# A change to a kernel

A Trainium2 kernel in raw Bass. Each change is traced through the code before it is run; then its result is given, and at the end why.

## The inputs

The reference program's inputs, by name, type and shape:

~~~text
x: float32 [12500, 256]
src: int32 [212500]
dst: int32 [212500]
edge_type_8: int32 [212500]
edge_weight: float32 [212500]
L0_gnn_weight: float32 [8, 8192]
L0_ffn_attention_mask: float32 [8, 1, 1, 512]
L0_ffn_wr: float32 [256, 1]
L0_ffn_br: float32 [1]
L0_ffn_w1: float32 [256, 1024]
L0_ffn_b1: float32 [1024]
L0_ffn_w2: float32 [1024, 256]
L0_ffn_b2: float32 [256]
L1_gnn_W: float32 [256, 256]
L1_gnn_att_src: float32 [4, 64]
L1_gnn_att_dst: float32 [4, 64]
L1_gnn_bias: float32 [256]
L1_ffn_Wg: float32 [256, 8]
L1_ffn_bg: float32 [8]
L1_ffn_W1: float32 [8, 256, 512]
L1_ffn_b1: float32 [8, 512]
L1_ffn_W2: float32 [8, 512, 256]
L1_ffn_b2: float32 [8, 256]
~~~

## The kernel

This version passes the check below. Parts that the changes do not touch are left out, as marked.

~~~python
from contextlib import ExitStack
import concourse.bass as bass
from concourse import mybir
F32 = mybir.dt.float32
I32 = mybir.dt.int32
ALU = mybir.AluOpType
ACT = mybir.ActivationFunctionType
AX = mybir.AxisListType
ds = bass.ds
P = 128
N = 12500
E = 212500
D = 256
HALVES = D // P
R = 8
# ... lines 16 to 18 left out
HEADS, CH = 4, 64
# ... lines 20 to 22 left out
ROW = -(-(-(-E // P)) // P) * P
CHUNKS = ROW
SPAN = 2
WIDE = SPAN * P
SPANS = CHUNKS // SPAN
# ... lines 28 to 31 left out
U = 16
GRP = 4
ITER = CHUNKS // U
SELS = 4
PICKS = 8
# ... lines 37 to 39 left out
RING = 7
EXT = D + 2 * HEADS
# ... lines 42 to 48 stand in the diff
        step(2 * i, i, 0, 2)
        step(2 * i + 1, i, 1, 2)
# ... lines 51 to 55 left out
def wait_past(eng, semaphore, n):
    if not isinstance(n, int) or n > 0:
        eng.wait_ge(semaphore, n)
def gnn_kernel(nc, a, out):
# ... lines 60 to 65 left out
    xp_table = dram("xp_table", [NP, EXT])
# ... lines 67 to 69 left out
    edge_rows = dram("edge_rows", [CHUNKS, 5, P])
    whole_rows = dram("whole_rows", [BATCHES, HEADS * BATCH])
    tail_rows = dram("tail_rows", [CHUNKS + 1, HEADS])
    with ctx:
# ... lines 74 to 81 left out
        def at(stack, name, shape, dt=F32):
            return stack.enter_context(nc.sbuf_tensor(name, shape, dt))
        def bank(stack, name, *shape, banks=1):
            t = stack.enter_context(nc.psum_tensor(name, [P, 512 * banks], F32))
            size = 1
            for n in shape:
                size *= n
            view = t[:, 0:size]
            return view.rearrange("p (a b) -> p a b", a=shape[0]) if len(shape) == 2 else view
# ... lines 91 to 115 left out
        with ExitStack() as st:
# ... lines 117 to 124 left out
            rows = at(st, "s1_rows", [P, 2, R, D])
            psT = [bank(st, f"s1_psT{b}", HALVES, P) for b in range(2)]
            psO = [bank(st, f"s1_psO{k}", R * P, banks=2) for k in range(HALVES)]
# ... lines 128 to 130 left out
            product = [sem(f"s1_product{k}") for k in range(HALVES)]
# ... lines 132 to 135 left out
            with nc.Block() as block:
# ... lines 137 to 156 left out
                def _(v):
                    def norm(t, i, b):
# ... lines 159 to 161 left out
                        v.sem_inc(stats_seen, 1)
# ... lines 163 to 166 left out
                    def evict(t, i, b):
                        v.wait_ge(product[0], t + 1)
                        wait_past(v, stored[b], 16 * i)
                        v.tensor_copy(rows[:, b, :, 0:P], psO[0][:, :].rearrange("p (r o) -> p r o", r=R)).then_inc(evicted[0], 1)
# ... lines 171 to 178 left out
                def _(act):
                    def copy_hT(t, b):
                        act.wait_ge(turned, t + 1)
                        act.activation(hT[:, b, :, :], psT[b][:, :, :], ACT.Copy).then_inc(hT_ready, 1)
                    def step(t, i, b, left):
                        if left:
                            wait_past(act, product[1], t)
                            copy_hT(t + 1, 1 - b)
                        act.wait_ge(product[1], t + 1)
# ... lines 188 to 197 left out
                def _(pe):
                    def turn(t, b):
                        pe.wait_ge(normed, t + 1)
                        for k in range(HALVES):
                            mm = pe.transpose(psT[b][:, k, :], h[:, b, k * P:(k + 1) * P], ident[:, :])
                        mm.then_inc(turned, 1)
                    def step(t, i, b, left):
                        pe.wait_ge(hT_ready, t + 1)
                        for k in range(HALVES):
# ... lines 207 to 209 left out
                            for c in range(R * P // 512):
                                mm = pe.matmul(psO[k][:, c * 512:(c + 1) * 512], hT[:, b, k, :],
# ... lines 212 to 217 left out
        def aggregate(name, table, sums, index, local, first, scale):
            with ExitStack() as st:
                rows = at(st, f"{name}_rows", [P, U, D])
                staged = at(st, f"{name}_staged", [P, U], I32)
                pick = at(st, f"{name}_pick", [P, PICKS, WIDE])
                part = [bank(st, f"{name}_part{k}", HALVES, 512, banks=HALVES)[:, :, 0:WIDE] for k in range(SELS)]
                idx_taken, idx_ready, idx_seen = sem(f"{name}_idx_taken"), sem(f"{name}_idx_ready"), sem(f"{name}_idx_seen")
                gathered = [sem(f"{name}_gathered{s}") for s in range(U)]
                picked, product, added, cleared = sem(f"{name}_picked"), sem(f"{name}_product"), sem(f"{name}_added"), sem(f"{name}_cleared")
                GROUPS = U // GRP
                with nc.Block() as block:
# ... lines 229 to 258 left out
                    def _(pe):
                        pe.sem_inc(product, 1)
                        with pe.Fori(0, ITER) as i:
                            for s in range(U):
# ... lines 263 to 267 left out
                                for k in range(HALVES):
                                    mm = pe.matmul(part[s // SPAN % SELS][:, k, :], rows[:, s, k * P:(k + 1) * P], pick[:, s % PICKS, :],
# ... lines 270 to 272 left out
                    def _(v):
# ... lines 274 to 276 left out
                        def add(d, w, at_node):
                            v.wait_ge(product, d * SPAN + 1)
                            v.wait_ge(added, d + 3)
                            v.tensor_tensor(sums[:, :, ds(at_node, WIDE)], sums[:, :, ds(at_node, WIDE)],
                                            part[(w - 1) % SELS][:, :, :], ALU.add).then_inc(added, 1)
# ... lines 282 to 296 left out
                        at_node = v.value_load(first[0:1, SPANS // 2:SPANS // 2 + 1], min_val=0, max_val=N)
                        add(SPANS, 0, at_node)
        def pair_up(v, first, alone, done):
            lower, upper = alone[:, 0:SPANS:2], alone[:, 1:SPANS:2]
# ... lines 301 to 306 left out
        with ExitStack() as st:
            first = at(st, "s2_first", [1, SPANS // 2 + 1], I32)
# ... lines 309 to 338 left out
        with ExitStack() as st:
# ... lines 340 to 370 left out
            with nc.Block() as block:
# ... lines 372 to 403 left out
                def _(act):
# ... lines 405 to 413 left out
                    def step(t, i, b, left):
# ... lines 415 to 417 left out
                        for k in range(2):
                            act.wait_ge(up_done[k], t + 1)
                            for c in range(4):
                                g = act.activation(hid[:, b, 4 * k + c, :], psG[k][:, c, :], ACT.Gelu_apprx_tanh,
                                                   bias=b1[:, 4 * k + c:4 * k + c + 1])
# ... lines 423 to 431 left out
                def _(pe):
                    def unturn(t, b):
                        pe.wait_ge(held, t + 1)
                        for k in range(HALVES):
                            mm = pe.transpose(psX[b][:, k * P:(k + 1) * P], fixed[:, b, k, :], ident[:, :])
                        mm.then_inc(unturned, 1)
                    def turn(t, b):
                        pe.wait_ge(normed, t + 1)
                        for k in range(HALVES):
                            mm = pe.transpose(psH[:, k, :], h[:, b, k * P:(k + 1) * P], ident[:, :])
                        mm.then_inc(turned, 1)
                    def step(t, i, b, left):
# ... lines 444 to 447 left out
                        for k in range(2):
                            wait_past(pe, active[k], t)
                            for c in range(4):
                                for half in range(HALVES):
                                    mm = pe.matmul(psG[k][:, c, :], w1[:, half, (4 * k + c) * P:(4 * k + c + 1) * P],
# ... lines 453 to 457 left out
                        for k in range(2):
                            pe.wait_ge(active[k], t + 1)
                            for c in range(4 * k, 4 * k + 4):
                                mm = pe.matmul(psY, hid[:, b, c, :], w2[:, c, :], start=(c == 0), stop=(c == H0 // P - 1))
# ... lines 462 to 497 left out
        with ExitStack() as st:
# ... lines 499 to 514 left out
            psU = bank(st, "s4_psU", NT)
            psA = bank(st, "s4_psA", NT)
# ... lines 517 to 519 left out
            with nc.Block() as block:
                @block.sync
                def _(sp):
                    sp.dma_start(br[:, :], a["br"].broadcast_to([P, 1])).then_inc(br_in, 16)
# ... lines 524 to 596 left out
        with ExitStack() as st:
            wp = at(st, "s5_wp", [P, HALVES, EXT])
# ... lines 599 to 608 left out
            xp = at(st, "s5_xp", [P, 2, EXT])
            psH = [bank(st, f"s5_psH{b}", HALVES, P) for b in range(2)]
            psP = [bank(st, f"s5_psP{b}", EXT) for b in range(2)]
            w_in, w_done, mid_in = sem("s5_w_in"), sem("s5_w_done"), [sem(f"s5_mid_in{b}") for b in range(2)]
            x2_done, stats_done, stats_seen, moments, rstd_step = sem("s5_x2_done"), sem("s5_stats"), sem("s5_stats_seen"), sem("s5_moments"), sem("s5_rstd_step")
            normed, turned, hT_ready, product = sem("s5_normed"), sem("s5_turned"), sem("s5_hT_ready"), sem("s5_product")
            xp_done = sem("s5_xp_done")
            x2_out, xp_out = ([sem(f"s5_{n}_out{b}") for b in range(2)] for n in ("x2", "xp"))
            with nc.Block() as block:
                @block.sync
                def _(sp):
# ... lines 620 to 629 left out
                    sp.dma_start(att[:, :, :], a["att"].broadcast_to([P, 2 * D]).rearrange("p (s c) -> p s c", s=2)).then_inc(w_in, 16)
# ... lines 631 to 642 left out
                def _(act):
                    def copy_hT(t, b):
                        act.wait_ge(turned, t + 1)
                        act.activation(hT[:, b, :, :], psH[b], ACT.Copy).then_inc(hT_ready, 1)
                    def step(t, i, b, left):
                        if left:
# ... lines 649 to 658 stand in the diff
                    for b in range(2):
                        act.wait_ge(xp_out[b], 16 * PAIRS)
                @block.tensor
                def _(pe):
                    def turn(t, b):
                        pe.wait_ge(normed, t + 1)
                        for k in range(HALVES):
                            mm = pe.transpose(psH[b][:, k, :], h[:, b, k * P:(k + 1) * P], ident[:, :])
                        mm.then_inc(turned, 1)
                    def step(t, i, b, left):
# ... lines 669 to 675 stand in the diff
                    pe.wait_ge(w_done, 2)
                    turn(0, 0)
                    by_tiles(pe, step)
                @block.vector
                def _(v):
# ... lines 681 to 685 left out
                    def moment(t, b):
# ... lines 687 to 689 left out
                        v.sem_inc(stats_seen, 1)
# ... lines 691 to 703 left out
                    v.tensor_tensor(terms[:, :, :, :], wp[:, :, 0:D].unsqueeze(2).broadcast_to([P, HALVES, 2, D]),
                                    att[:, :, :].unsqueeze(1).broadcast_to([P, HALVES, 2, D]), ALU.mult).then_inc(w_done, 1)
                    v.wait_ge(w_done, 1)
                    v.tensor_reduce(wp[:, :, D:EXT], terms[:, :, :, :].rearrange("p k s (h c) -> p k (s h) c", h=HEADS),
                                    AX.X, ALU.add).then_inc(w_done, 1)
                    by_tiles(v, step)
        end_stage()
        sums = at(ctx, "sums8", [P, HALVES, NP + P])
        edge_info = ExitStack()
        local = at(edge_info, "s7_local", [P, CHUNKS])
        first = at(edge_info, "s7_first", [1, CHUNKS // 2 + 1], I32)
        joins = at(edge_info, "s7_joins", [P, 3, BATCHES])
        apart_rows = at(edge_info, "s7_apart_rows", [BATCHES, BATCH])
        in_batch = at(edge_info, "s7_in_batch", [P, BATCH])
        of_head = at(edge_info, "s7_of_head", [P, P])
        begins = at(edge_info, "s7_begins", [P, 2])
        LATER, FIRST, WHOLE = range(3)
        with ExitStack() as st:
# ... lines 722 to 725 left out
            chunk_ends = at(st, "s7_chunk_ends", [P, CHUNKS], I32)
            chunk_first = at(st, "s7_chunk_first", [P, CHUNKS], I32)
            alone = at(st, "s7_alone", [1, CHUNKS], I32)
# ... lines 729 to 741 left out
            by_head = at(st, "s7_by_head", [BATCHES, 4, HEADS, BATCH])
            line_i = at(st, "s7_line_i", [P, 1], I32)
            part_i = at(st, "s7_part_i", [P, 2], I32)
            part = at(st, "s7_part", [P, 2])
            col_i = at(st, "s7_col_i", [P, P], I32)
            col_h = at(st, "s7_col_h", [P, P])
            psB = [bank(st, f"s7_psB{k}", P) for k in range(2)]
            psS = bank(st, "s7_psS", 1)
            psJ = bank(st, "s7_psJ", 3, BATCHES)
# ... lines 751 to 755 left out
            last_at = (P - 1) * CHUNKS
            with nc.Block() as block:
                @block.sync
                def _(sp):
# ... lines 760 to 764 left out
                    sp.dma_start(chunk_first[:, :], a["dst_chunk"][0:1, :].broadcast_to([P, CHUNKS])).then_inc(chunks_in, 16)
                    sp.dma_start(alone[:, :], a["dst_chunk"][0:1, :]).then_inc(chunks_in, 16)
                    sp.dma_start(head_ends[:, :], ends_flat[0:CHUNKS].rearrange("(b s) -> b s", s=BATCH)).then_inc(chunks_in, 16)
                    sp.dma_start(tail_ends[:, :], ends_flat[last_at:last_at + CHUNKS].rearrange("(b s) -> b s", s=BATCH)).then_inc(chunks_in, 16)
                    sp.dma_start(tail_before[:, :], ends_flat[last_at - 1:last_at - 1 + CHUNKS].rearrange("(b s) -> b s", s=BATCH)).then_inc(chunks_in, 16)
# ... lines 770 to 779 left out
                def _(pe):
# ... lines 781 to 786 left out
                    for j in range(3):
                        mm = pe.transpose(psJ[:, j, :], by_head[:, j, :, :].rearrange("b h s -> b (h s)"), ident[0:BATCHES, 0:BATCHES])
                    mm.then_inc(joins_turned, 1)
                @block.vector
                def _(v):
                    count = [0]
                    def then(ins):
                        count[0] += 1
                        ins.then_inc(step_done, 1)
                        v.wait_ge(step_done, count[0])
# ... lines 797 to 816 left out
                    then(v.scalar_tensor_tensor(out=loops[:, :], in0=loops[:, :], scalar=1.0, in1=loop[:, :],
                                                op0=ALU.is_equal, op1=ALU.mult))
                    v.tensor_scalar(edges[:, :, TIMES, :], tiled(loops), 1.0, None, ALU.add).then_inc(edges_made, 1)
                    v.wait_ge(chunks_in, 96)
                    v.tensor_tensor(local[:, :], chunk_first[:, :], chunk_ends[:, :], ALU.subtract)
                    upper = first[:, 1:CHUNKS // 2 + 1]
                    then(v.memset(first[:, 0:1], 0))
                    then(v.tensor_scalar(upper, alone[:, 1:CHUNKS:2], 16, None, ALU.logical_shift_left))
                    then(v.tensor_tensor(upper, upper, alone[:, 0:CHUNKS:2], ALU.bitwise_or))
                    v.wait_ge(made7, 2)
                    then(v.tensor_scalar(part_i[:, 0:1], line_i[:, :], BATCH - 1, None, ALU.bitwise_and))
                    then(v.tensor_scalar(part_i[:, 1:2], line_i[:, :], BATCH.bit_length() - 1, None, ALU.logical_shift_right))
                    then(v.tensor_copy(part[:, :], part_i[:, :]))
                    then(v.tensor_scalar(col_i[:, :], col_i[:, :], BATCH.bit_length() - 1, None, ALU.logical_shift_right))
                    then(v.tensor_copy(col_h[:, :], col_i[:, :]))
                    then(v.tensor_scalar(in_batch[:, :], window[:, 0:BATCH], part[:, 0:1], None, ALU.is_equal))
                    then(v.tensor_scalar(of_head[:, :], col_h[:, :], part[:, 1:2], None, ALU.is_equal))
                    then(v.tensor_scalar(begins[:, 0:1], part[:, 0:1], 0.0, None, ALU.is_equal))
                    then(v.tensor_scalar(begins[:, 1:2], part[:, 0:1], 0.0, None, ALU.is_gt))
# ... lines 836 to 840 left out
                    def each_head(t):
                        return t[:, :].unsqueeze(1).broadcast_to([BATCHES, HEADS, BATCH])
# ... lines 843 to 845 left out
                    then(v.tensor_copy(by_head[:, FIRST, :, 0:1], apart_rows[:, 0:1].unsqueeze(1).broadcast_to([BATCHES, HEADS, 1])))
# ... lines 847 to 851 left out
        with ExitStack() as st:
            rows = at(st, "s8_rows", [P, 2 * BATCH, EXT])
# ... lines 854 to 858 left out
            tails_by_head = at(st, "s8_tails_by_head", [BATCHES, 2, P])
            logits_now = at(st, "s8_logits_now", [P, 2, HEADS, BATCH])
# ... lines 861 to 867 stand in the diff
            score = at(st, "s8_score", [P, P + 1])
            top = at(st, "s8_top", [P, P])
# ... lines 870 to 876 left out
            sum_carried = at(st, "s8_sum_carried", [P, 1])
            fades = at(st, "s8_fades", [P, 2])
            top_row = at(st, "s8_top_row", [1, P + BATCH])
            sum_row = at(st, "s8_sum_row", [1, P + BATCH])
            fade_row = at(st, "s8_fade_row", [1, P])
            part = [bank(st, f"s8_part{k}", HALVES, P) for k in range(4)]
            psL = bank(st, "s8_psL", 2, P)
            psR = bank(st, "s8_psR", 2, P)
            psC = bank(st, "s8_psC", 2, 2)
            psW = bank(st, "s8_psW", P + BATCH)
            TOPS, SUMS = 0, 1
# ... lines 888 to 892 left out
            cleared = sem("s8_cleared")
            rows_scaled, apart_done, picked, product, added = (sem(f"s8_{n}") for n in ("rows_scaled", "apart_done", "picked", "product", "added"))
# ... lines 895 to 902 left out
            with nc.Block() as block:
                @block.sync
                def _(sp):
                    def load_index(n, b):
                        sp.dma_start(index[:, b, :], a["src_chunk"][:, ds(n * BATCH, BATCH)]).then_inc(index_in[b], 16)
                    def load_edges(n, b):
                        for h in range(HEADS):
# ... lines 910 to 923 left out
                    sp.dma_start(tail_rows[1:CHUNKS + 1, :].rearrange("(q j) h -> q j h", q=P), rows[:, BATCH:BATCH + KR, D + HEADS:EXT]).then_inc(tails_out, 16)
                    sp.dma_start(tail_rows[0:1, :], rows[0:1, BATCH, D + HEADS:EXT]).then_inc(tails_out, 16)
                    sp.wait_ge(tails_out, 32)
                    sp.dma_start(tails[:, 1, :], tail_rows[1:CHUNKS + 1, :].rearrange("(b s) h -> b (s h)", s=BATCH)).then_inc(tails_in, 16)
                    sp.dma_start(tails[:, 0, :], tail_rows[0:CHUNKS, :].rearrange("(b s) h -> b (s h)", s=BATCH)).then_inc(tails_in, 16)
# ... lines 929 to 932 left out
                def _(pool):
                    def gather(s, b):
                        pool.indirect_dma_start(out=rows[:, b * BATCH + s, :], out_offset=None, in_=xp_table[:, :],
                                                in_offset=bass.IndirectOffsetOnAxis(ap=index[:, b, s:s + 1], axis=0)).then_inc(gathered[b], 16)
# ... lines 937 to 943 stand in the diff
                    pool.wait_ge(tail_index_in, 16)
                    for j in range(KR):
                        pool.indirect_dma_start(out=rows[:, BATCH + j, :], out_offset=None, in_=xp_table[:, :],
# ... lines 947 to 956 left out
                        gathers(i, 1)
                @block.scalar
                def _(act):
                    def matrices(m, half, reused=True):
                        if reused:
                            act.wait_ge(product, m * GRP - 2)
                        act.sem_inc(pick_go, 1)
                        for j in range(GRP):
                            act.activation(apart[:, half * GRP + j, :], window[:, 0:P], ACT.Abs,
                                           bias=local[:, ds(m * GRP + j, 1)]).then_inc(apart_done, 1)
                        act.wait_ge(apart_done, m * GRP + GRP)
                        act.activation(pick[:, half * GRP:(half + 1) * GRP, :], apart[:, half * GRP:(half + 1) * GRP, :],
                                       ACT.Relu, bias=ones[:, 0:1], scale=-1.0).then_inc(picked, 1)
                    def take_logits(i, b):
                        act.wait_ge(gathered[b], LANDED * i + LANDED)
                        act.activation(logits_now[:, :, :, :], rows[:, b * BATCH:(b + 1) * BATCH, D:EXT].rearrange("p s (k h) -> p k h s", k=2),
                                       ACT.Copy).then_inc(logits_taken, 1)
                    def exponents(n):
                        act.wait_ge(below_top, 2 * n + 2)
                        act.sem_inc(exp_go, 1)
                        act.activation(weight[:, :], score[:, :], ACT.Exp).then_inc(exp_done, 1)
                    def keep_shares(n, b):
                        act.wait_ge(shares_turned, n + 1)
                        act.activation(share[:, b, :], psW[:, 0:P], ACT.Copy).then_inc(share_ready, 1)
                        act.activation(old_share[:, b, :], psW[:, P:P + BATCH], ACT.Copy).then_inc(share_ready, 1)
                    def body(i, b, more=True, most=True):
                        n = 2 * i + b
                        for g in range(BATCH // GRP):
                            if most or g < BATCH // GRP - 2:
                                matrices(n * (BATCH // GRP) + g + 2, g % 2)
# ... lines 987 to 1003 left out
                def _(pe):
                    def turn_logits(n):
                        pe.wait_ge(logits_taken, n + 1)
                        for k in range(2):
                            mm = pe.transpose(psL[:, k, :], logits_now[:, k, :, :].rearrange("p h s -> p (h s)"), ident[:, :])
                        mm.then_inc(logits_turned, 1)
# ... lines 1010 to 1012 left out
                    def return_top(n):
                        pe.wait_ge(top_row_done, n + 1)
                        pe.sem_inc(return_go, 1)
# ... lines 1016 to 1022 left out
                    def return_sum(n):
                        pe.wait_ge(sum_row_done, n + 1)
                        pe.sem_inc(return_go, 1)
                        pe.transpose(psC[:, SUMS, 0:1], sum_row[0:1, 0:P], ident[0:1, 0:1])
                        pe.transpose(psC[:, SUMS, 1:2], sum_row[0:1, BATCH:BATCH + P], ident[0:1, 0:1]).then_inc(sum_returned, 1)
                    def turn_shares(n):
                        pe.wait_ge(shared, n + 1)
# ... lines 1030 to 1049 stand in the diff
                                turn_top(n + 1)
                            if more and s == 17:
                                return_top(n + 1)
                            if more and s == 22:
                                turn_sum(n + 1)
                            if more and s == 24:
                                return_sum(n + 1)
                            if more and s == 28:
                                turn_shares(n + 1)
                    pe.sem_inc(product, 2)
                    pe.wait_ge(tails_cut, 2)
                    for k in range(2):
                        mm = pe.transpose(psL[:, k, 0:BATCHES], tails_by_head[:, k, :], ident[0:BATCHES, 0:BATCHES])
                    mm.then_inc(tails_turned, 1)
                    pe.wait_ge(borders_made, 2)
# ... lines 1065 to 1076 left out
                def _(v):
# ... lines 1078 to 1157 left out
                    def shares(n):
                        v.wait_ge(inverse, n + 1)
# ... lines 1160 to 1172 stand in the diff
                                                   skip_runtime_bounds_check_because="a destination, at most N")
                                for at_node in (both & 0xffff, both >> 16)]
                    def add(c, at_node, s, b):
                        v.wait_ge(product, c + 3)
                        v.wait_ge(added, c + 5)
                        v.scalar_tensor_tensor(out=sums[:, :, ds(at_node, P)], in0=sums[:, :, ds(at_node, P)], scalar=old_share[:, b, s:s + 1],
                                               in1=part[s % 4], op0=ALU.mult, op1=ALU.add).then_inc(added, 1)
# ... lines 1180 to 1186 stand in the diff
                                if s == 13:
                                    border_logits(n + 1)
# ... lines 1189 to 1207 left out
                                if s == 28:
                                    shares(n + 1)
                                    old_shares(n + 1)
                            if s % 2 == 0:
                                at_node = nodes(n * (BATCH // 2) + s // 2)
                            add(n * BATCH + s - 2, at_node[s % 2], (s - 2) % BATCH, b if s >= 2 else 1 - b)
                            if more:
                                if s == 12:
                                    own_logits(i + b, 1 - b)
                                if s == 13:
                                    logits_ahead(n + 1, 1 - b)
# ... lines 1219 to 1231 left out
                                if s == 26:
                                    running_sums(n + 1, 1 - b)
                                if s == 27:
                                    inverses(n + 1)
                    v.memset(sums[:, :, :], 0.0).then_inc(cleared, 1)
                    v.memset(part[2][:, :, :], 0.0).then_inc(cleared, 1)
                    v.memset(part[3][:, :, :], 0.0).then_inc(cleared, 1)
                    v.memset(old_share[:, 1, :], 0.0).then_inc(cleared, 1)
                    v.memset(top_row[:, :], 0.0).then_inc(cleared, 1)
                    v.memset(sum_row[:, :], 0.0).then_inc(cleared, 1)
                    v.memset(psC[:, TOPS, :], -BIG).then_inc(cleared, 1)
                    v.memset(psC[:, SUMS, :], 0.0).then_inc(cleared, 1)
                    v.sem_inc(added, 3)
                    v.wait_ge(tails_in, 32)
                    v.tensor_tensor(tails_by_head[:, 0, :].rearrange("b (h s) -> b h s", h=HEADS), tails[:, 0, :].rearrange("b (s h) -> b h s", h=HEADS),
                                    apart_rows[:, :].unsqueeze(1).broadcast_to([BATCHES, HEADS, BATCH]), ALU.add).then_inc(tails_cut, 1)
                    v.tensor_copy(tails_by_head[:, 1, :].rearrange("b (h s) -> b h s", h=HEADS),
                                  tails[:, 1, :].rearrange("b (s h) -> b h s", h=HEADS)).then_inc(tails_cut, 1)
# ... lines 1250 to 1253 left out
                    v.wait_ge(cleared, 8)
# ... lines 1255 to 1279 left out
                    with v.Fori(0, BATCHES // 2 - 1) as i:
                        body(i, 0)
                        body(i, 1)
                    body(BATCHES // 2 - 1, 0)
                    body(BATCHES // 2 - 1, 1, more=False)
                    at_node = nodes(CHUNKS // 2)
                    for s in range(2):
                        add(CHUNKS - 2 + s, at_node[s], BATCH - 2 + s, 1)
        edge_info.close()
        end_stage()
        w1_b1 = at(ctx, "exp_w1_b1", [P, X, HALVES * H1 + H1 // P])
        w2 = at(ctx, "exp_w2", [P, X, H1 // P * D])
        b2 = at(ctx, "exp_b2", [P, X, D])
# ... lines 1293 to 1301 left out
        with ExitStack() as st:
            wg = at(st, "s9_wg", [P, HALVES, X])
            bg = at(st, "s9_bg", [P, X])
            bias = at(st, "s9_bias", [P, D])
# ... lines 1306 to 1308 left out
            part = at(st, "s9_part", [P, 2, D])
# ... lines 1310 to 1331 left out
            psX = [bank(st, f"s9_psX{b}", D) for b in range(2)]
            psC = [bank(st, f"s9_psC{b}", 2 * X) for b in range(2)]
            psH = [bank(st, f"s9_psH{b}", HALVES, P) for b in range(2)]
            psR = [bank(st, f"s9_psR{b}", X) for b in range(2)]
            w_in, x_in, x3_out = sem("s9_w_in"), [sem(f"s9_x_in{b}") for b in range(2)], [sem(f"s9_x3_out{b}") for b in range(2)]
            held_go, held, unturned, z_done, below_done, exp_done = (sem(f"s9_{n}") for n in ("held_go", "held", "unturned", "z_done", "below_done", "exp_done"))
# ... lines 1338 to 1344 left out
            with nc.Block() as block:
                @block.sync
                def _(sp):
# ... lines 1348 to 1357 left out
                    sp.dma_start(bias[:, :], a["att_bias"].broadcast_to([P, D])).then_inc(w_in, 16)
                    sp.dma_start(wg[:, :, :], a["gate_w"]).then_inc(w_in, 16)
                    sp.dma_start(bg[:, :], a["gate_b"].broadcast_to([P, X])).then_inc(w_in, 16)
                    sp.dma_start(w1_b1[:, :, :], a["exp_w1_b1"]).then_inc(exp_in, 16)
                    sp.dma_start(w2[:, :, :], a["exp_w2"]).then_inc(exp_in, 16)
                    sp.dma_start(b2[:, :, :].rearrange("p x d -> p (x d)"), a["exp_b2"].broadcast_to([P, X * D])).then_inc(exp_in, 16)
# ... lines 1364 to 1367 left out
                def _(pool):
# ... lines 1369 to 1377 left out
                    def order(t, b):
                        pool.wait_ge(compared, 2 * t + 2)
                        pool.sem_inc(order_go, 1)
# ... lines 1381 to 1383 left out
                    def scatter(t, b):
                        pool.wait_ge(moved_done, 2 * t + 2)
                        pool.sem_inc(scatter_go, 1)
# ... lines 1387 to 1402 left out
                def _(act):
                    def hold(t, b):
                        act.sem_inc(held_go, 1)
                        act.activation(fixed[:, b, :, :], sums[:, :, ds(t * P, P)], ACT.Copy).then_inc(held, 1)
                    def exp_below(t, b):
                        act.wait_ge(z_done, t + 1)
                        wait_past(act, x3_done, t - 1)
                        act.activation(below[:, b, :], z[:, b, :], ACT.Relu, scale=-1.0).then_inc(below_done, 1)
                        act.wait_ge(below_done, t + 1)
                        act.activation(below[:, b, :], below[:, b, :], ACT.Exp, scale=-1.0).then_inc(exp_done, 1)
                    def step(t, i, b, left):
# ... lines 1414 to 1420 left out
                        act.activation(hT[:, b, :, :], psH[b], ACT.Copy).then_inc(hT_ready, 1)
                        act.wait_ge(normed, t + 1)
                        act.wait_ge(held, t + 1)
                        act.sem_inc(kept_go, 1)
                        act.activation(sums[:, :, ds(t * P, P)], h[:, b, :].rearrange("p (k c) -> p k c", k=HALVES), ACT.Copy).then_inc(kept, 1)
                        if not isinstance(t, int) or t > 3:
                            move(t - 4, i - 2, b)
                    def move(t, i, b):
# ... lines 1429 to 1431 left out
                        act.sem_inc(kept_go, 1)
                        act.activation(staged[:, b, :], slots[:, ds(t, 1), :].rearrange("p o j -> p (o j)"), ACT.Copy).then_inc(moved_done, 1)
                        act.activation(moved[:, b, :].rearrange("p (k c) -> p k c", k=HALVES), sums[:, :, ds(t * P, P)], ACT.Copy).then_inc(moved_done, 1)
# ... lines 1435 to 1441 left out
                def _(pe):
                    def unturn(t, b):
                        pe.wait_ge(held, t + 1)
                        for k in range(HALVES):
                            mm = pe.transpose(psX[b][:, k * P:(k + 1) * P], fixed[:, b, k, :], ident[:, :])
                        mm.then_inc(unturned, 1)
# ... lines 1448 to 1451 left out
                    def step(t, i, b, left):
                        if left == 2:
                            pe.wait_ge(z_done, t + 1)
# ... lines 1455 to 1457 left out
                        for k in range(HALVES):
                            mm = pe.transpose(psH[b][:, k, :], h[:, b, k * P:(k + 1) * P], ident[:, :])
                        mm.then_inc(turned, 1)
                        pe.wait_ge(hT_ready, t + 1)
                        wait_past(pe, gated, t - 1)
                        for k in range(HALVES):
                            mm = pe.matmul(psR[b], hT[:, b, k, :], wg[:, k, :], start=(k == 0), stop=(k == HALVES - 1))
                        mm.then_inc(scored, 1)
# ... lines 1466 to 1473 left out
                    number(NT - 1, (NT - 1) % 2)
                @block.vector
# ... lines 1476 to 1484 stand in the diff
                        v.scalar_tensor_tensor(out=part[:, b, :], in0=z[:, b, :], scalar=0.0, in1=x2[:, b, :],
                                               op0=ALU.max, op1=ALU.add).then_inc(part_done, 1)
                    def residual(t, i, b):
# ... lines 1488 to 1490 left out
                        v.scalar_tensor_tensor(out=x3[:, b, :], in0=below[:, b, :], scalar=-1.0, in1=part[:, b, :],
# ... lines 1492 to 1495 left out
                    def moment(t, b):
                        v.wait_ge(stats_done, t + 1)
                        v.sem_inc(stats_seen, 1)
# ... lines 1499 to 1508 left out
                    def compare(t, b):
                        v.wait_ge(gated, t + 1)
                        other = gate[:, b, :].unsqueeze(1).broadcast_to([P, X, X])
                        own = gate[:, b, :].unsqueeze(2).broadcast_to([P, X, X])
                        v.tensor_tensor(ties[:, b, :, :], other, own, ALU.is_equal).then_inc(compared, 1)
                        v.tensor_tensor(wins[:, b, :, :], other, own, ALU.is_gt).then_inc(compared, 1)
                    def choose(t, b):
                        v.wait_ge(ordered, 2 * t + 2)
                        v.sem_inc(rank_go, 1)
# ... lines 1518 to 1538 left out
                    def note(t, b):
                        v.wait_ge(place_step, 5 * t + 5)
                        v.sem_inc(noted_go, 1)
                        v.tensor_copy(slots[:, ds(t, 1), 1], second[:, b, :])
                        v.tensor_tensor(slots[:, ds(t, 1), 0], both[:, b, :], second[:, b, :], ALU.subtract).then_inc(placed, 1)
                    def step(t, i, b, left):
                        one, two, three, four = (True,) * 4 if not isinstance(t, int) else (t > 0, t > 1, t > 2, t > 3)
                        if left:
                            total(t + 1, i + b, 1 - b)
                        if four:
# ... lines 1549 to 1601 left out
        with ExitStack() as st:
# ... lines 1603 to 1618 left out
            with nc.Block() as block:
                @block.sync
                def _(sp):
                    sp.wait_ge(zero_made, 1)
                    sp.dma_start(exp_rows[X * CAP:X * CAP + X * P, :].rearrange("(k p) d -> p k d", p=P),
                                 zeros[:, :].unsqueeze(1).broadcast_to([P, X, D])).then_inc(left_over_out, 16)
# ... lines 1625 to 1638 left out
                    def then(ins):
                        steps[0] += 1
                        ins.then_inc(step_done, 1)
                        v.wait_ge(step_done, steps[0])
# ... lines 1643 to 1671 left out
        with ExitStack() as st:
            rows = at(st, "s11_rows", [P, 2, D])
# ... lines 1674 to 1687 left out
            with nc.Block() as block:
# ... lines 1689 to 1709 left out
                def _(act):
# ... lines 1711 to 1719 left out
                    def gelu(t, b):
                        act.wait_ge(up_done, t + 1)
                        wait_past(act, down_done, t - 1)
                        for c in range(H1 // P):
                            g = act.activation(hid[:, b, c, :], psG[b][:, c, :], ACT.Gelu,
                                               bias=w1_now[:, b, HALVES * H1 + c:HALVES * H1 + c + 1])
# ... lines 1726 to 1739 left out
                def _(pe):
                    def turn(t, i, b):
                        pe.wait_ge(rows_in[b], 16 * i + 16)
                        wait_past(pe, hT_ready, t - 1)
                        for k in range(HALVES):
                            mm = pe.transpose(psH[b][:, k, :], rows[:, b, k * P:(k + 1) * P], ident[:, :])
# ... lines 1746 to 1923 left out
~~~

## The check

Each version is built for the chip and then run in the instruction-level simulator with its race detector on. The run must end, and the outputs must be finite and agree with the reference within bounds. A version can fail by a data race, a semaphore race, a deadlock, NaN or inf, wrong values, a read of memory that it has not written, or a refusal by the build. The simulator fills memory that was never written with NaN and refuses most reads of bytes that still belong to an earlier tile.

## Change 1, to the kernel above

~~~diff
--- before.py
+++ after.py
@@ -42,7 +42,6 @@
 BATCH = 32
 BATCHES = CHUNKS // BATCH
 LANDED = 16 * BATCH
-SCALED = 4
 CUT, GOES, BACK, NEW, TIMES = range(5)
 def by_tiles(eng, step, pairs=PAIRS, peel=1):
     for i in range(peel):
@@ -649,10 +648,8 @@
                             copy_hT(t + 1, 1 - b)
                         act.wait_ge(product, t + 1)
                         wait_past(act, xp_out[b], 16 * i)
-                        act.activation(xp[:, b, 0:D].rearrange("p (k h j) -> p k h j", k=HALVES, h=HEADS),
-                                       psP[b][:, 0:D].rearrange("p (h k j) -> p k h j", k=HALVES, h=HEADS), ACT.Copy).then_inc(xp_done, 1)
-                        act.activation(xp[:, b, D:EXT], psP[b][:, D:EXT], ACT.Copy).then_inc(xp_done, 1)
-                        act.wait_ge(xp_done, 2 * t + 2)
+                        act.activation(xp[:, b, :], psP[b], ACT.Copy).then_inc(xp_done, 1)
+                        act.wait_ge(xp_done, t + 1)
                         act.dma_start(xp_table[ds(t * P, P), :], xp[:, b, :]).then_inc(xp_out[b], 16)
                     copy_hT(0, 0)
                     by_tiles(act, step)
@@ -669,7 +666,7 @@
                         if left:
                             turn(t + 1, 1 - b)
                         pe.wait_ge(hT_ready, t + 1)
-                        wait_past(pe, xp_done, 2 * t)
+                        wait_past(pe, xp_done, t)
                         for k in range(HALVES):
                             mm = pe.matmul(psP[b], hT[:, b, k, :], wp[:, k, :], start=(k == 0), stop=(k == HALVES - 1))
                         mm.then_inc(product, 1)
@@ -861,7 +858,6 @@
             borders = at(st, "s8_borders", [P, BATCHES, 2])
             apart = at(st, "s8_apart", [P, 2 * GRP, P])
             pick = at(st, "s8_pick", [P, 2 * GRP, P])
-            scaled = at(st, "s8_scaled", [P, SCALED, D])
             share = at(st, "s8_share", [P, 2, P])
             old_share = at(st, "s8_old_share", [P, 2, BATCH])
             to_node = at(st, "s8_to_node", [P, P])
@@ -937,7 +933,7 @@
                     def gathers(i, b):
                         pool.wait_ge(index_in[b], 16 * i + 16)
                         for g in range(BATCH // GRP):
-                            pool.wait_ge(rows_scaled, (2 * i + b - 2) * BATCH + (g + 1) * GRP)
+                            pool.wait_ge(product, (2 * i + b - 2) * BATCH + (g + 1) * GRP + 2)
                             pool.sem_inc(gather_go, 1)
                             for s in range(g * GRP, (g + 1) * GRP):
                                 gather(s, b)
@@ -1030,20 +1026,20 @@
                         pe.transpose(psW[:, 0:P], spare[:, :], ident[:, :])
                         pe.wait_ge(old_kept, n + 1)
                         pe.matmul(psW[:, P:P + BATCH], of_head[:, :], old_part[:, :], start=True, stop=True).then_inc(shares_turned, 1)
-                    def combine(n, s):
+                    def combine(n, s, b):
                         c = n * BATCH + s
-                        pe.wait_ge(rows_scaled, c + 1)
                         if s % GRP == 0:
+                            pe.wait_ge(rows_scaled, n * (BATCH // GRP) + s // GRP + 1)
                             pe.wait_ge(picked, n * (BATCH // GRP) + s // GRP + 1)
                         pe.wait_ge(added, c + 2)
                         for k in range(HALVES):
-                            mm = pe.matmul(part[s % 4][:, k, :], scaled[:, s % SCALED, k * P:(k + 1) * P], pick[:, s % (2 * GRP), :],
+                            mm = pe.matmul(part[s % 4][:, k, :], rows[:, b * BATCH + s, k:D:HALVES], pick[:, s % (2 * GRP), :],
                                            start=True, stop=True)
                         mm.then_inc(product, 1)
                     def body(i, b, more=True):
                         n = 2 * i + b
                         for s in range(BATCH):
-                            combine(n, s)
+                            combine(n, s, b)
                             if more and s == 9:
                                 turn_logits(n + 1)
                             if more and s == 15:
@@ -1160,13 +1156,12 @@
                         v.tensor_tensor(spare[:, :], weight[:, 0:P], total[:, :], ALU.mult).then_inc(shared, 1)
                     def old_shares(n):
                         v.tensor_scalar(old_part[:, :], in_batch[:, :], sum_carried[:, 0:1], total[:, 0:1], ALU.mult, ALU.mult).then_inc(old_kept, 1)
-                    def scale(n, b, s):
-                        if s == 0:
+                    def scale(n, b, g):
+                        if g == 0:
                             v.wait_ge(share_ready, 2 * n + 2)
-                        v.tensor_tensor(scaled[:, s % SCALED, :].rearrange("p (k h j) -> p k h j", k=HALVES, h=HEADS),
-                                        rows[:, b * BATCH + s, 0:D].rearrange("p (k h j) -> p k h j", k=HALVES, h=HEADS),
-                                        share[:, b, s::BATCH].unsqueeze(1).unsqueeze(3).broadcast_to([P, HALVES, HEADS, CH // HALVES]),
-                                        ALU.mult).then_inc(rows_scaled, 1)
+                        four = rows[:, b * BATCH + g * GRP:b * BATCH + (g + 1) * GRP, 0:D].rearrange("p s (h c) -> p s h c", h=HEADS)
+                        v.tensor_tensor(four, four, share[:, b, :].rearrange("p (h s) -> p s h", h=HEADS)[:, g * GRP:(g + 1) * GRP, :]
+                                        .unsqueeze(3).broadcast_to([P, GRP, HEADS, CH]), ALU.mult).then_inc(rows_scaled, 1)
                     def nodes(pair):
                         both = v.value_load(first[0:1, ds(pair, 1)], min_val=0, max_val=2 ** 31 - 1)
                         return [nc.s_assert_within(at_node, min_val=0, max_val=N,
@@ -1180,7 +1175,8 @@
                     def body(i, b, more=True):
                         n = 2 * i + b
                         for s in range(BATCH):
-                            scale(n, b, s)
+                            if s % GRP == 0:
+                                scale(n, b, s // GRP)
                             if more:
                                 if s == 12:
                                     bring_top(n + 1)
@@ -1476,9 +1472,8 @@
                 def _(v):
                     def total(t, i, b):
                         v.wait_ge(unturned, t + 1)
-                        v.tensor_tensor(z[:, b, :].rearrange("p (h k j) -> p h k j", h=HEADS, k=HALVES),
-                                        psX[b].rearrange("p (k h j) -> p h k j", h=HEADS, k=HALVES),
-                                        bias[:, :].rearrange("p (h k j) -> p h k j", h=HEADS, k=HALVES), ALU.add).then_inc(z_done, 1)
+                        v.tensor_tensor(z[:, b, :].rearrange("p (c k) -> p c k", k=HALVES), psX[b].rearrange("p (k c) -> p c k", k=HALVES),
+                                        bias[:, :].rearrange("p (c k) -> p c k", k=HALVES), ALU.add).then_inc(z_done, 1)
                     def positive(t, i, b):
                         v.wait_ge(x_in[b], 16 * i + 16)
                         v.wait_ge(z_done, t + 1)
~~~

### Trace

1. The hunks, in order.
   - `SCALED = 4` goes.
   - Stage 5 ACT: two copies `psP[b]` → `xp`, the first of them permuting, become one straight copy of `EXT` columns. `xp_done` rises by 1 per tile, and its waits become `t + 1` (ACT) and `t` (PE).
   - The `scaled` tile (4 × 256 fp32, 4 KiB per partition) goes.
   - Pool `gathers` waits on `product` with + 2 in place of `rows_scaled`.
   - PE `combine` takes `b`, reads `rows[..., k:D:HALVES]`, and waits on `rows_scaled` once per four chunks.
   - DVE `scale` works in place on four rows of `rows`, and `body` calls it at `s % GRP == 0`.
   - Stage 9 `total` unpermutes `psX` with (k c) → (c k).

2. Stage 5 counts. At t = 0, ACT waits `product >= 1`, copies, `xp_done` = 1, waits 1, issues the DMA. At t = 1 it waits 2. At t = 2 it first waits `xp_out[0] >= 16` (i = 1), so the DMA of tile 0 has read `xp[:, 0]`. PE at t = 2 rewrites `psP[0]` after `wait_past(pe, xp_done, 2)`, so tiles 0 and 1 are out of PSUM; at t = 0 the wait is dropped and nothing is there to protect. The last tile keeps the same relation. The copy is [P, 264] from a 264-column bank view, fp32, legal for ACT, and the matmul writes all 264 columns.

3. Table layout. Before, column k*128 + h*32 + j held feature h*64 + k*32 + j; now column f holds feature f. Columns D to EXT, the logits, stay where they were, so `take_logits` and the tail DMAs on `D + HEADS:EXT` get the same values. The printed readers of `xp_table` are the two gathers of stage 8, and they take whole rows.

4. Does `scale` multiply each column by its own head's share? The old operand `share[:, b, s::BATCH]` takes elements h*32 + s. The new view "(h s) -> s h" has strides s: 1, h: 32, so for g = 1 the slice covers s = 4..7 and element (s, h) is h*32 + s. It broadcasts over 64 columns, and `four` puts head h at h*64..h*64+63, the natural layout of step 3. Shapes are [128, 4, 4, 64] on all three operands, at most three free dims each, the same number as the old k, h, j form and inside the three 3-D patterns the Trainium skill gives for this instruction (page on DVE scalar operands). All operands start at partition 0, so no quadrant hazard arises. Input and output are the same pattern, not shifted. The Trainium skill's VectorE page bars 2-port modes for `tensor_tensor`, so partial-overlap trouble has no place here.

5. Are output partitions still uniform in head? `combine` with k = 0 takes columns 0, 2, ..., 254, with k = 1 columns 1, 3, ..., 255: 128 each. Partition m of `part[:, k, :]` is feature 2m + k, whose head is (2m + k) // 64 = m // 32. `add` scales by `old_share[:, b, s:s + 1]`, one value per partition for both k. That value comes from `of_head`, true where column >> 5 equals line >> 5, so partition m gets head m // 32. A plain k*P split would have broken this; the stride of 2 matches it.

6. Stage 9. `hold` copies `sums`, `unturn` puts partition m of half k at `psX` column k*128 + m, which is feature 2m + k. `total` reads `psX` at k*128 + c and writes `z` at 2c + k, with `bias` at 2c + k. Features come out natural, as the old (h k j) form gave. One PSUM input only. `kept` writes its own (k c) layout from `h` and is unaffected.

7. `rows_scaled` against `combine`. For n = 0, s = 0 PE waits 1, s = 4 waits 2, s = 28 waits 8; n = 1, s = 0 waits 9. DVE increments 8 times per batch, since `s % GRP == 0` happens eight times. At n = 51, s = 28 the wait is 416 = 52*8. At s = 1..3 no new wait is needed, because one instruction scaled all four rows.

8. Can DVE and PE block each other? With the initial `product` = 2 and `added` = 3, DVE at s = 0 scales rows 0-3, then `add(-2)` waits 1 and 3, giving `added` = 4; `add(-1)` waits 2 and 4, giving 5. PE's combines 0..3 need `added` 2..5. At s = 2, `add(0)` waits `product >= 3`, met by combine 0. At s = 4, group 1 is scaled before `add(2)`; combine 4 needs `added >= 6`, given by `add(0)`. At a batch edge `scale(n, b, 0)` waits `share_ready`; PE issues `turn_shares(n)` after combine 28 of batch n-1, whose rows were scaled at its s = 28 call, which precedes `shares`. No cycle.

9. Rows now stay in use until PE has read them. Does the gather wait cover that? Combine c leaves `product` at c + 3. For n = 2, g = 0 Pool waits 0*32 + 4 + 2 = 6, which is combine 3 done, the last reader of rows 0-3. For g = 7 it waits 34, combine 31. A middle trip, n = 21 (slot 1), g = 3: 19*32 + 16 + 2 = 626 = combine 623 + 3, with 623 = 19*32 + 15. The increment rides on the k = 1 matmul, and the TensorE page says matmuls finish in program order, so k = 0 is over as well. DVE's in-place write precedes through PE's `rows_scaled` wait, and the logit reads of batch n-2 precede through its shares.

10. Early Pool waits. The loop that calls `gathers` starts at i = 1: for b = 0 the targets are 6 to 34; for b = 1 they go from 38 to 66. All are positive, and `pe.sem_inc(product, 2)` stands before PE's first wait. All increments of `product` come from PE. The tail rows' use of slot 1 is guarded in left-out lines that the diff does not alter.

11. Does the later gather starve the pipeline? Batch n+1's last gathers need only combine 31 of batch n-1. DVE and PE use batch n+1's logits at s = 9 and beyond in batch n, after that product. No circle.

12. In-place scale against other accesses. Before scaling batch n, DVE waits `share_ready >= 2n + 2`, which follows from logits taken after `gathered[b]` reached all 32 rows. ACT's `take_logits` of the next batch reads the other slot and columns from D. While PE reads group g, DVE writes group g + 1 in other rows. DVE itself does not read scaled columns again. The new stationary operand is fp32 in SBUF with a free step of 2 within the row; partition dim is untouched.

13. Weighing. No fault was found in layout, counts or ordering. The riskiest new access is the gather overwriting rows that PE reads directly; `pool.wait_ge(product, (2 * i + b - 2) * BATCH + (g + 1) * GRP + 2)` closes it exactly. What remains is left-out users of `rows_scaled` or of the feature order, which no printed line shows. The forecast is a pass.

Verdict before the run: it passes the check (chance of passing: 90 in 100).

### Result

The version passed the check. It also gave the right result on a Trainium2 chip.

## Why change 1 passed

A near version failed with a data race:

~~~text
RaceCondition: Single-core race (core 0)
WRITE(s8_scaled) without proper synchronization with prior op READ(s8_scaled) which is PE instruction #7107, but this WRITE is only synchronized with PE instructions through #7106.
Prior Instruction I-4028 :  PE Matmult wait:S[s8_added]>=R[PE_tmp_4025] out=[dt.float32@s8_sides0_set:[[512, 128], [1, 128]]] in=[dt.float32@s8_pick_set:[[1024, 128], [1, 128]], dt.float32@s8_scaled_set:[[1024, 128], [1, 128]]] start_tensor_calc=True stop_tensor_calc=True tile_size=(128, 128) tile_position=(0, 0) 
[cut]
~~~

From that version to this one (the hunks that bear on the fault; 11 others are left out):

~~~diff
--- before.py
+++ after.py
@@ -43,7 +43,4 @@
 BATCHES = CHUNKS // BATCH
 LANDED = 16 * BATCH
-SCALED = 4
-SUMS_AT = 8
-LAG = 4
 CUT, GOES, BACK, NEW, TIMES = range(5)
 def by_tiles(eng, step, pairs=PAIRS, peel=1):
@@ -864,5 +859,4 @@
             apart = at(st, "s8_apart", [P, 2 * GRP, P])
             pick = at(st, "s8_pick", [P, 2 * GRP, P])
-            scaled = at(st, "s8_scaled", [P, SCALED, D])
             share = at(st, "s8_share", [P, 2, P])
             old_share = at(st, "s8_old_share", [P, 2, BATCH])
@@ -941,5 +934,5 @@
                         pool.wait_ge(index_in[b], 16 * i + 16)
                         for g in range(BATCH // GRP):
-                            pool.wait_ge(rows_scaled, (2 * i + b - 2) * BATCH + (g + 1) * GRP)
+                            pool.wait_ge(product, (2 * i + b - 2) * BATCH + (g + 1) * GRP + 2)
                             pool.sem_inc(gather_go, 1)
                             for s in range(g * GRP, (g + 1) * GRP):
@@ -1034,12 +1027,12 @@
                         pe.wait_ge(old_kept, n + 1)
                         pe.matmul(psW[:, P:P + BATCH], of_head[:, :], old_part[:, :], start=True, stop=True).then_inc(shares_turned, 1)
-                    def combine(n, s):
+                    def combine(n, s, b):
                         c = n * BATCH + s
-                        pe.wait_ge(rows_scaled, c + 1)
                         if s % GRP == 0:
+                            pe.wait_ge(rows_scaled, n * (BATCH // GRP) + s // GRP + 1)
                             pe.wait_ge(picked, n * (BATCH // GRP) + s // GRP + 1)
                         pe.wait_ge(added, c + 2)
                         for k in range(HALVES):
-                            mm = pe.matmul(part[s % SUMS_AT][:, k, :], scaled[:, s % SCALED, k * P:(k + 1) * P], pick[:, s % (2 * GRP), :],
+                            mm = pe.matmul(part[s % 4][:, k, :], rows[:, b * BATCH + s, k:D:HALVES], pick[:, s % (2 * GRP), :],
                                            start=True, stop=True)
                         mm.then_inc(product, 1)
@@ -1060,5 +1053,5 @@
                             if more and s == 28:
                                 turn_shares(n + 1)
-                    pe.sem_inc(product, LAG)
+                    pe.sem_inc(product, 2)
                     pe.wait_ge(tails_cut, 2)
                     for k in range(2):
@@ -1164,11 +1157,10 @@
                     def old_shares(n):
                         v.tensor_scalar(old_part[:, :], in_batch[:, :], sum_carried[:, 0:1], total[:, 0:1], ALU.mult, ALU.mult).then_inc(old_kept, 1)
-                    def scale(n, b, s):
-                        if s == 0:
+                    def scale(n, b, g):
+                        if g == 0:
                             v.wait_ge(share_ready, 2 * n + 2)
-                        v.tensor_tensor(scaled[:, s % SCALED, :].rearrange("p (k h j) -> p k h j", k=HALVES, h=HEADS),
-                                        rows[:, b * BATCH + s, 0:D].rearrange("p (k h j) -> p k h j", k=HALVES, h=HEADS),
-                                        share[:, b, s::BATCH].unsqueeze(1).unsqueeze(3).broadcast_to([P, HALVES, HEADS, CH // HALVES]),
-                                        ALU.mult).then_inc(rows_scaled, 1)
+                        four = rows[:, b * BATCH + g * GRP:b * BATCH + (g + 1) * GRP, 0:D].rearrange("p s (h c) -> p s h c", h=HEADS)
+                        v.tensor_tensor(four, four, share[:, b, :].rearrange("p (h s) -> p s h", h=HEADS)[:, g * GRP:(g + 1) * GRP, :]
+                                        .unsqueeze(3).broadcast_to([P, GRP, HEADS, CH]), ALU.mult).then_inc(rows_scaled, 1)
                     def nodes(pair):
                         both = v.value_load(first[0:1, ds(pair, 1)], min_val=0, max_val=2 ** 31 - 1)
@@ -1177,12 +1169,13 @@
                                 for at_node in (both & 0xffff, both >> 16)]
                     def add(c, at_node, s, b):
-                        v.wait_ge(product, c + LAG + 1)
-                        v.wait_ge(added, c + SUMS_AT + 1)
+                        v.wait_ge(product, c + 3)
+                        v.wait_ge(added, c + 5)
                         v.scalar_tensor_tensor(out=sums[:, :, ds(at_node, P)], in0=sums[:, :, ds(at_node, P)], scalar=old_share[:, b, s:s + 1],
-                                               in1=part[s % SUMS_AT], op0=ALU.mult, op1=ALU.add).then_inc(added, 1)
+                                               in1=part[s % 4], op0=ALU.mult, op1=ALU.add).then_inc(added, 1)
                     def body(i, b, more=True):
                         n = 2 * i + b
                         for s in range(BATCH):
-                            scale(n, b, s)
+                            if s % GRP == 0:
+                                scale(n, b, s // GRP)
                             if more:
                                 if s == 12:
@@ -1214,5 +1207,5 @@
                             if s % 2 == 0:
                                 at_node = nodes(n * (BATCH // 2) + s // 2)
-                            add(n * BATCH + s - LAG, at_node[s % 2], (s - LAG) % BATCH, b if s >= LAG else 1 - b)
+                            add(n * BATCH + s - 2, at_node[s % 2], (s - 2) % BATCH, b if s >= 2 else 1 - b)
                             if more:
                                 if s == 12:
~~~

With `scaled` gone, the PE reads `rows` directly, so a gather for batch n must not overwrite a row that a combine of batch n-2 has yet to read. The old wait on `rows_scaled` proved only that the DVE was finished. The new line is `pool.wait_ge(product, (2 * i + b - 2) * BATCH + (g + 1) * GRP + 2)`. `product` starts at 2 and is c + 3 after combine c, so for n = 2, g = 0 the wait is 6, exactly combine 3.

The near version shows the same hazard on the old buffer. There `product` starts at `LAG` = 4 and is c + 5 after combine c. Before scaling chunk c, the last add was c - 5, which waited for `product` >= c, so only combine c - 5 was proved. Slot `s % SCALED` with `SCALED` = 4 was last read by combine c - 4, one further. The message agrees: the write is synchronized only through PE #7106, and #7107 still reads `s8_scaled`. #7107 is likely the first matmul of combine c - 4.

The passing kernel before the change, with a lag of 2, proved combine c - 3 by the same count. This version has no `scaled` ring: an in-place scale follows the gather through `share_ready`. The rule comes from the code's counts and the message: a rewrite by another engine needs a wait that covers its last reader.

The trace in hindsight. Step 9 decided it: the Pool wait recounts to 6, 34 and 626. Steps 4 to 6 recount too: the head of feature 2m + k is m // 32, which suits `k:D:HALVES` and one `old_share` value per partition. Step 7's 416 equals 52 × 8.

Step 10 left the tail rows' use of slot 1 to left-out lines, and step 13 left unseen users of `rows_scaled` and of the feature order open. The pass leaves no reported fault in either. The chip's right result is given separately from the simulator's pass.

To carry over. When a staging ring is removed and the consumer engine reads the landing buffer directly, check that the refill waits for that consumer's completion, and recount the wait from the semaphore's starting value and the lag to the last reader of each slot.
